# Moving the softmax-denominator gather and reciprocal from the attention pass into the self-message pass, and dropping an edge-pass tile

A Trainium2 kernel in raw Bass, reviewed for correctness before it was run.

## The reference

~~~python
import numpy as np
import jax
import jax.numpy as jnp
def _softmax(x, axis=-1):
    return jax.nn.softmax(x, axis=axis)
def _gelu(x):
    return jax.nn.gelu(x, approximate=True)
def _silu(x):
    return jax.nn.silu(x)
def _sigmoid(x):
    return jax.nn.sigmoid(x)
def _layernorm(x, axis=-1, eps=1e-05):
    m = jnp.mean(x, axis=axis, keepdims=True)
    v = jnp.var(x, axis=axis, keepdims=True)
    return (x - m) / jnp.sqrt(v + eps)
def _scatter_add(tgt, idx, src, axis=0):
    return tgt.at[idx].add(src)
def _segment_sum(src, seg, n):
    return jax.ops.segment_sum(src, seg, n)
kernel_name = 'mk_gps_d1_gnn_r8_bff0fb'
def setup_inputs(seed: int=0):
    np.random.seed(seed)
    _w = jnp.asarray
    def _rec_inputs():
        import jax
        import jax.numpy as jnp
        _gk = jax.random.key(seed)
        x = -0.0001126 + 1 * jax.random.normal(jax.random.fold_in(_gk, 1), (6250, 256), jnp.float32)
        src = jax.random.randint(jax.random.fold_in(_gk, 2), (200000,), 0, 6250, jnp.int32)
        dst = jax.random.randint(jax.random.fold_in(_gk, 3), (200000,), 0, 6250, jnp.int32)
        _o = jnp.argsort(dst, stable=True)
        src = src[_o]
        dst = dst[_o]
        return (x, src, dst)
    x, src, dst = _rec_inputs()
    def _L0_gnn_setup():
        import jax, jax.numpy as jnp
        import numpy as np
        N, IN_CH, HID, HEADS, OUT_CH, E = (3750, 256, 128, 4, 256, 60000)
        NEG_SLOPE = 0.2
        def gat_conv(x, W, a_src, a_dst, bias, src, dst, heads, out_ch, concat):
            n = x.shape[0]
            h = (x @ W).reshape(n, heads, out_ch)
            al_s = jnp.einsum('nhc,hc->nh', h, a_src)
            al_d = jnp.einsum('nhc,hc->nh', h, a_dst)
            logits = jax.nn.leaky_relu(al_s[src] + al_d[dst], NEG_SLOPE)
            m = jax.lax.stop_gradient(jax.ops.segment_max(logits, dst, num_segments=n))
            e = jnp.exp(logits - m[dst])
            denom = jax.ops.segment_sum(e, dst, num_segments=n)
            alpha = e / denom[dst]
            msg = h[src] * alpha[:, :, None]
            out = jax.ops.segment_sum(msg, dst, num_segments=n)
            out = out.reshape(n, heads * out_ch) if concat else out.mean(axis=1)
            return out + bias
        key = jax.random.key(seed)
        ks = jax.random.split(key, 12)
        s = lambda fin: 1.0 / np.sqrt(fin)
        return {'x': jax.random.normal(ks[0], (N, IN_CH), jnp.float32), 'edge_index': jax.random.randint(ks[1], (2, E), 0, N, jnp.int32), 'W1': jax.random.normal(ks[2], (IN_CH, HEADS * HID), jnp.float32) * s(IN_CH), 'a_src1': jax.random.normal(ks[3], (HEADS, HID), jnp.float32) * s(HID), 'a_dst1': jax.random.normal(ks[4], (HEADS, HID), jnp.float32) * s(HID), 'b1': jnp.zeros((HEADS * HID,), jnp.float32), 'prelu_w': jnp.asarray(0.25, jnp.float32), 'W2': jax.random.normal(ks[5], (HEADS * HID, OUT_CH), jnp.float32) * s(HEADS * HID), 'a_src2': jax.random.normal(ks[6], (1, OUT_CH), jnp.float32) * s(OUT_CH), 'a_dst2': jax.random.normal(ks[7], (1, OUT_CH), jnp.float32) * s(OUT_CH), 'b2': jnp.zeros((OUT_CH,), jnp.float32)}
    _L0_gnn_all = _L0_gnn_setup()
    _L0_gnn_in = {k: v for k, v in _L0_gnn_all.items() if k in ('W1', 'a_src1', 'a_dst1', 'b1', 'prelu_w', 'W2', 'a_src2', 'a_dst2', 'b2')}
    del _L0_gnn_all
    def _L0_mix_setup():
        import jax, jax.numpy as jnp
        import numpy as np
        import math
        EMBED = 256
        HEADS = 4
        HEAD_DIM = EMBED // HEADS
        OUT_DIM = 256
        LN_EPS = 1e-05
        def _qkv_init(key):
            spread = math.sqrt(3.0 / EMBED)
            gain, delta = (0.01, 0.01)
            w = jax.random.uniform(key, (EMBED, EMBED), minval=-spread, maxval=spread) * gain
            return w + delta * jnp.eye(EMBED, dtype=w.dtype)
        def _layer_norm(x, g, b):
            mu = jnp.mean(x, axis=-1, keepdims=True)
            var = jnp.mean(jnp.square(x - mu), axis=-1, keepdims=True)
            return (x - mu) * jax.lax.rsqrt(var + LN_EPS) * g + b
        def _split_heads(x, B, S):
            return x.reshape(B, S, HEADS, HEAD_DIM).transpose(0, 2, 1, 3)
        key = jax.random.key(seed)
        ks = jax.random.split(key, 6)
        seq = jax.random.normal(ks[0], (4, 1024, EMBED), dtype=jnp.float32)
        wq = _qkv_init(ks[1])
        wk = _qkv_init(ks[2])
        wv = _qkv_init(ks[3])
        bound = 1.0 / math.sqrt(EMBED)
        wo = jax.random.uniform(ks[4], (OUT_DIM, EMBED), minval=-bound, maxval=bound)
        bo = jax.random.uniform(ks[5], (OUT_DIM,), minval=-bound, maxval=bound)
        ln_k_g = jnp.ones((HEAD_DIM,), jnp.float32)
        ln_k_b = jnp.zeros((HEAD_DIM,), jnp.float32)
        ln_v_g = jnp.ones((HEAD_DIM,), jnp.float32)
        ln_v_b = jnp.zeros((HEAD_DIM,), jnp.float32)
        return {'seq': seq, 'wq': wq, 'wk': wk, 'wv': wv, 'wo': wo, 'bo': bo, 'ln_k_g': ln_k_g, 'ln_k_b': ln_k_b, 'ln_v_g': ln_v_g, 'ln_v_b': ln_v_b}
    _L0_mix_all = _L0_mix_setup()
    _L0_mix_in = {k: v for k, v in _L0_mix_all.items() if k in ('wq', 'wk', 'wv', 'wo', 'bo', 'ln_k_g', 'ln_k_b', 'ln_v_g', 'ln_v_b')}
    del _L0_mix_all
    def _L0_ffn_setup():
        import jax, jax.numpy as jnp
        import numpy as np
        TOP_K = 2
        key = jax.random.key(seed)
        ks = jax.random.split(key, 4)
        B, L, D, H, E = (8, 512, 256, 1024, 8)
        s = 0.02
        return {'x': jax.random.normal(ks[0], (B, L, D), jnp.float32), 'Wg': jax.random.normal(ks[1], (D, E), jnp.float32) * s, 'bg': jnp.zeros((E,), jnp.float32), 'W1': jax.random.normal(ks[2], (E, D, H), jnp.float32) * s, 'b1': jnp.zeros((E, H), jnp.float32), 'W2': jax.random.normal(ks[3], (E, H, D), jnp.float32) * s, 'b2': jnp.zeros((E, D), jnp.float32)}
    _L0_ffn_all = _L0_ffn_setup()
    _L0_ffn_in = {k: v for k, v in _L0_ffn_all.items() if k in ('Wg', 'bg', 'W1', 'b1', 'W2', 'b2')}
    del _L0_ffn_all
    return {'x': x, 'src': src, 'dst': dst, 'L0_gnn_W1': _L0_gnn_in['W1'], 'L0_gnn_a_src1': _L0_gnn_in['a_src1'], 'L0_gnn_a_dst1': _L0_gnn_in['a_dst1'], 'L0_gnn_b1': _L0_gnn_in['b1'], 'L0_gnn_prelu_w': _L0_gnn_in['prelu_w'], 'L0_gnn_W2': _L0_gnn_in['W2'], 'L0_gnn_a_src2': _L0_gnn_in['a_src2'], 'L0_gnn_a_dst2': _L0_gnn_in['a_dst2'], 'L0_gnn_b2': _L0_gnn_in['b2'], 'L0_mix_wq': _L0_mix_in['wq'], 'L0_mix_wk': _L0_mix_in['wk'], 'L0_mix_wv': _L0_mix_in['wv'], 'L0_mix_wo': _L0_mix_in['wo'], 'L0_mix_bo': _L0_mix_in['bo'], 'L0_mix_ln_k_g': _L0_mix_in['ln_k_g'], 'L0_mix_ln_k_b': _L0_mix_in['ln_k_b'], 'L0_mix_ln_v_g': _L0_mix_in['ln_v_g'], 'L0_mix_ln_v_b': _L0_mix_in['ln_v_b'], 'L0_ffn_Wg': _L0_ffn_in['Wg'], 'L0_ffn_bg': _L0_ffn_in['bg'], 'L0_ffn_W1': _L0_ffn_in['W1'], 'L0_ffn_b1': _L0_ffn_in['b1'], 'L0_ffn_W2': _L0_ffn_in['W2'], 'L0_ffn_b2': _L0_ffn_in['b2']}
def reference(x, src, dst, L0_gnn_W1, L0_gnn_a_src1, L0_gnn_a_dst1, L0_gnn_b1, L0_gnn_prelu_w, L0_gnn_W2, L0_gnn_a_src2, L0_gnn_a_dst2, L0_gnn_b2, L0_mix_wq, L0_mix_wk, L0_mix_wv, L0_mix_wo, L0_mix_bo, L0_mix_ln_k_g, L0_mix_ln_k_b, L0_mix_ln_v_g, L0_mix_ln_v_b, L0_ffn_Wg, L0_ffn_bg, L0_ffn_W1, L0_ffn_b1, L0_ffn_W2, L0_ffn_b2):
    import jax
    import jax.numpy as jnp
    def _L0_gnn_ref(x, edge_index, W1, a_src1, a_dst1, b1, prelu_w, W2, a_src2, a_dst2, b2):
        import jax, jax.numpy as jnp
        import numpy as np
        N, IN_CH, HID, HEADS, OUT_CH, E = (3750, 256, 128, 4, 256, 60000)
        NEG_SLOPE = 0.2
        def gat_conv(x, W, a_src, a_dst, bias, src, dst, heads, out_ch, concat):
            n = x.shape[0]
            h = (x @ W).reshape(n, heads, out_ch)
            al_s = jnp.einsum('nhc,hc->nh', h, a_src)
            al_d = jnp.einsum('nhc,hc->nh', h, a_dst)
            logits = jax.nn.leaky_relu(al_s[src] + al_d[dst], NEG_SLOPE)
            m = jax.lax.stop_gradient(jax.ops.segment_max(logits, dst, num_segments=n))
            e = jnp.exp(logits - m[dst])
            denom = jax.ops.segment_sum(e, dst, num_segments=n)
            alpha = e / denom[dst]
            msg = h[src] * alpha[:, :, None]
            out = jax.ops.segment_sum(msg, dst, num_segments=n)
            out = out.reshape(n, heads * out_ch) if concat else out.mean(axis=1)
            return out + bias
        n = x.shape[0]
        loop = jnp.arange(n, dtype=edge_index.dtype)
        src = jnp.concatenate([edge_index[0], loop])
        dst = jnp.concatenate([edge_index[1], loop])
        h = gat_conv(x, W1, a_src1, a_dst1, b1, src, dst, HEADS, HID, concat=True)
        h = jnp.where(h >= 0, h, prelu_w * h)
        z = gat_conv(h, W2, a_src2, a_dst2, b2, src, dst, 1, OUT_CH, concat=False)
        return z
    def _L0_mix_ref(seq, wq, wk, wv, wo, bo, ln_k_g, ln_k_b, ln_v_g, ln_v_b):
        import jax, jax.numpy as jnp
        import numpy as np
        import math
        EMBED = 256
        HEADS = 4
        HEAD_DIM = EMBED // HEADS
        OUT_DIM = 256
        LN_EPS = 1e-05
        def _qkv_init(key):
            spread = math.sqrt(3.0 / EMBED)
            gain, delta = (0.01, 0.01)
            w = jax.random.uniform(key, (EMBED, EMBED), minval=-spread, maxval=spread) * gain
            return w + delta * jnp.eye(EMBED, dtype=w.dtype)
        def _layer_norm(x, g, b):
            mu = jnp.mean(x, axis=-1, keepdims=True)
            var = jnp.mean(jnp.square(x - mu), axis=-1, keepdims=True)
            return (x - mu) * jax.lax.rsqrt(var + LN_EPS) * g + b
        def _split_heads(x, B, S):
            return x.reshape(B, S, HEADS, HEAD_DIM).transpose(0, 2, 1, 3)
        B, S, _ = seq.shape
        q = _split_heads(seq @ wq.T, B, S)
        k = _split_heads(seq @ wk.T, B, S)
        v = _split_heads(seq @ wv.T, B, S)
        k = _layer_norm(k, ln_k_g, ln_k_b)
        v = _layer_norm(v, ln_v_g, ln_v_b)
        kv = jnp.einsum('bhsd,bhse->bhde', k, v) / S
        ga = jnp.einsum('bhsd,bhde->bhse', q, kv)
        ga = ga.transpose(0, 2, 1, 3).reshape(B, S, EMBED)
        return ga @ wo.T + bo
    def _L0_ffn_ref(x, Wg, bg, W1, b1, W2, b2):
        import jax, jax.numpy as jnp
        import numpy as np
        TOP_K = 2
        B, L, D = x.shape
        E = W1.shape[0]
        xf = x.reshape(-1, D)
        gate_logits = xf @ Wg + bg
        top_w, top_i = jax.lax.top_k(gate_logits, TOP_K)
        top_w = jax.nn.softmax(top_w, axis=-1)
        w_dense = jnp.sum(jax.nn.one_hot(top_i, E, dtype=xf.dtype) * top_w[..., None], axis=1)
        out = jnp.zeros_like(xf)
        for e in range(E):
            h = jax.nn.gelu(xf @ W1[e] + b1[e], approximate=False)
            out = out + w_dense[:, e:e + 1] * (h @ W2[e] + b2[e])
        return out.reshape(B, L, D)
    edge_index = jnp.stack([src, dst])
    xn = _layernorm(x, axis=-1)
    x = x + _L0_gnn_ref(xn, edge_index, L0_gnn_W1, L0_gnn_a_src1, L0_gnn_a_dst1, L0_gnn_b1, L0_gnn_prelu_w, L0_gnn_W2, L0_gnn_a_src2, L0_gnn_a_dst2, L0_gnn_b2) + _L0_mix_ref(xn[None], L0_mix_wq, L0_mix_wk, L0_mix_wv, L0_mix_wo, L0_mix_bo, L0_mix_ln_k_g, L0_mix_ln_k_b, L0_mix_ln_v_g, L0_mix_ln_v_b)[0]
    x = x + _L0_ffn_ref(_layernorm(x, axis=-1)[None], L0_ffn_Wg, L0_ffn_bg, L0_ffn_W1, L0_ffn_b1, L0_ffn_W2, L0_ffn_b2)[0]
    return x
_drawn_inputs = setup_inputs
def setup_inputs(seed=0):
    import zlib
    import numpy as np
    out = dict(_drawn_inputs(seed))
    spreads = {'L0_gnn_b1': (0.0, 0.1),
     'L0_gnn_b2': (0.0, 0.1),
     'L0_mix_ln_k_g': (1.0, 0.6),
     'L0_mix_ln_k_b': (0.0, 0.8),
     'L0_mix_ln_v_g': (1.0, 0.6),
     'L0_mix_ln_v_b': (0.0, 0.8),
     'L0_ffn_bg': (0.0, 0.283),
     'L0_ffn_b1': (0.0, 0.308),
     'L0_ffn_b2': (0.0, 0.1)}
    factors = {'L0_gnn_a_dst1': 24.208,
     'L0_gnn_a_src2': 21.594,
     'L0_gnn_a_dst2': 64.0,
     'L0_mix_wq': 6.863,
     'L0_mix_wk': 7.263,
     'L0_mix_wv': 7.437,
     'L0_mix_wo': 6.791,
     'L0_mix_bo': 3.206}
    for name, (base, spread) in spreads.items():
        noise = np.random.default_rng([zlib.crc32(name.encode()), seed]).standard_normal(out[name].shape)
        drawn = base * np.exp(spread * noise) if base else spread * noise
        out[name] = jnp.asarray(drawn.astype(out[name].dtype))
    for name, factor in factors.items():
        out[name] = (out[name] * factor).astype(out[name].dtype)
    return out
~~~

## The kernel before

This version passed the check below.

Parts that the change does not touch are left out, as marked.

~~~python
from contextlib import ExitStack
import concourse.bass as bass
from concourse import mybir
ALU = mybir.AluOpType
ACT = mybir.ActivationFunctionType
F32 = mybir.dt.float32
I32 = mybir.dt.int32
BF16 = mybir.dt.bfloat16
AX_X = mybir.AxisListType.X
P = 128
N = 6250
D = 256
DK = D // P
NT = -(-N // P)
NP = NT * P
LAST = N - (NT - 1) * P
U = 7
TRIPS = NT // U
UPARTS = ((0, 4), (4, U))
assert TRIPS * U == NT
EDGES = 200000
TPS = 2
BLOCK_BITS = (P * TPS).bit_length() - 1
BLOCKS = -(-EDGES // (P * TPS))
C = BLOCKS * TPS
EP = C * P
HEADS1 = 4
F1 = 512
MIX_HEADS = 8
HD = 64
EPS = 1e-5
SLOPE = 0.2
BIG = 1e30
W = P
NW = NP // W
STEPS = BLOCKS + NW - 1
SJ = -(-STEPS // P)
SP = SJ * P
G = 2
RING = 6
SETS = 3
AHEAD = 2
ROW_TILES = -(-C // P)
GATHERS = 4
LANDINGS = 4
CHUNK = 4
FAR = 2.0 ** 100
OUT_OF_RANGE = 1 << 20
NEXP = 8
HID = 1024
TT = (2 * N + NEXP * (P - 1)) // P
SLOTS = TT * P
class Memory:
# ... lines 54 to 59 left out
    def sb(self, name, shape, dt=F32):
        return self.ctx.enter_context(self.nc.sbuf_tensor(f"{self.stage}_{name}", shape, dt))
    def ps(self, name, shape, dt=F32):
        return self.ctx.enter_context(self.nc.psum_tensor(f"{self.stage}_{name}", shape, dt))
    def swdge_sem(self, name):
        self.sems.append(self.program.enter_context(self.nc.semaphore(f"{self.stage}_{name}")))
        return self.sems[-1]
    def sem(self, name, starts=0):
        self.sems.append(self.ctx.enter_context(self.nc.semaphore(f"{self.stage}_{name}")))
# ... lines 69 to 81 left out
def part_of(j):
    return 0 if j < UPARTS[0][1] else 1
def spread(ap, axis, n):
    shape = list(ap.shape)
    return ap.unsqueeze(axis).to_broadcast(shape[:axis] + [n] + shape[axis:])
# ... lines 87 to 99 left out
def node_pass(nc, k, d):
    with ExitStack() as ctx:
# ... lines 102 to 148 left out
        XPARTS = [(c, min(c + 10, NT)) for c in range(0, NT, 10)]
# ... lines 150 to 179 left out
        WLOADS = 14
        m.clear_semaphores()
        with nc.Block() as block:
# ... lines 183 to 201 left out
            def _(act):
# ... lines 203 to 222 left out
                nc.scalar.activation(half[:, :], var[:, :], ACT.Sqrt, bias=eps[:, 0:1]).then_inc(root_done, 1)
                def copy_turned(t, j, done, copied):
                    act.wait_ge(done, t + 1)
                    nc.scalar.copy(xT[:, j % 2, :, :].rearrange("p k n -> p (k n)"), pT[:, j % 2, 0:D]).then_inc(copied, 1)
                with act.Fori(0, TRIPS) as i:
# ... lines 228 to 244 left out
            def _(dve):
# ... lines 246 to 286 left out
                dve.wait_ge(root_done, 1)
                nc.vector.reciprocal(rstd[:, :], half[:, :])
                nc.vector.tensor_scalar(var[:, :], var[:, :], EPS, None, ALU.add)
                dve.drain()
# ... lines 291 to 297 left out
                dve.drain()
                def norm(t, j, of, done):
                    nc.vector.tensor_scalar(xn[:, j, :], of, mean[:, bass.ds(t, 1)], rstd[:, bass.ds(t, 1)],
                                            ALU.subtract, ALU.mult).then_inc(done, 1)
                with dve.Fori(0, TRIPS) as i:
                    for j in range(U):
                        norm(i * U + j, j, x[:, i * U + j, :], normed)
                    for j in range(U):
# ... lines 306 to 314 left out
                        dve.wait_ge(rooted, t + 1)
                        nc.vector.reciprocal(srec[:, b, :], sroot[:, b, :])
                        dve.drain()
                        after(dve, kv_scaled, t)
# ... lines 319 to 343 left out
                with dve.Fori(0, TRIPS) as i:
                    norm2(i * U, 0)
                    norm2(i * U + 1, 1)
                    for j in range(U):
# ... lines 348 to 352 left out
                        nc.vector.tensor_tensor(x[:, t, :], pH[:, j % 2, 0:D], x[:, t, :], ALU.add).then_inc(base_ready, 1)
            @block.gpsimd
            def _(pool):
                pool.wait_ge(weights_ready, 1)
                with pool.Fori(0, TRIPS) as i:
                    for j in range(U):
                        t = i * U + j
                        after(pool, kv_normed, t + 1)
                        for s in range(2):
                            last = nc.gpsimd.tensor_tensor(
                                kvg[:, j % 2, s * D:(s + 1) * D].rearrange("p (h e) -> p h e", e=HD),
                                kvn[:, j % 2, s * D:(s + 1) * D].rearrange("p (h e) -> p h e", e=HD),
# ... lines 365 to 367 left out
                        after(pool, kv_used, i)
                        nc.gpsimd.tensor_tensor(kv[:, j, 0:D].rearrange("p (h e) -> p h e", e=HD),
                                                kvg[:, j % 2, 0:D].rearrange("p (h e) -> p h e", e=HD),
                                                spread(shifts[:, 0, :], 1, 4), ALU.add).then_inc(k_ready, 1)
            @block.tensor
            def _(pe):
# ... lines 374 to 380 left out
                nc.tensor.matmul(pS[:, 0:2, :].rearrange("p q n -> p (q n)"), zero[:, 0:P], zero[:, :], start=True, stop=False,
                                 skip_group_check=True)
                def turn(t, j, ready, done):
                    pe.wait_ge(ready, t + 1)
                    for kk in range(DK):
                        last = nc.tensor.transpose(pT[:, j % 2, kk * P:(kk + 1) * P], xn[:, j, kk * P:(kk + 1) * P],
                                                   k["ident"][:, :])
                    last.then_inc(done, 1)
                with pe.Fori(0, TRIPS) as i:
                    turn(i * U, 0, normed, turned)
# ... lines 391 to 444 left out
def edge_pass(nc, k, d):
    with ExitStack() as ctx:
        m = Memory(nc, ctx, "edge")
        tiles_leq = k["tiles_leq"]
        tile_i = m.sb("tile_i", [P, NT], I32)
        run_i = m.sb("run_i", [P, NT, P], I32)
        run_f = m.sb("run_f", [P, NT, P])
        rowend = m.sb("rowend", [P, NT])
        rowstart = m.sb("rowstart", [P, NT])
        tmp = m.sb("tmp", [P, NT])
        follow = m.sb("follow", [P, P])
        carry = m.sb("carry", [P, P])
        pick = m.sb("pick", [P, P])
        bound_i = m.sb("bound_i", [P, NW], I32)
        bound = m.sb("bound", [P, NW])
        window_i = m.sb("window_i", [P, NW], I32)
        window = m.sb("window", [P, NW])
        leq_w = m.sb("leq_w", [P, NW])
        at_window = m.sb("at_window", [P, SJ])
        etile = m.sb("etile", [P, SJ])
        over = m.sb("over", [P, SJ])
        lift = m.sb("lift", [P, SJ])
        offset_i = m.sb("offset_i", [P, SJ], I32)
        offset_f = m.sb("offset_f", [P, SJ])
        off_t = m.sb("off_t", [SJ, P], I32)
        src_i = m.sb("src_i", [P, SJ, TPS * P], I32)
        dst_i = m.sb("dst_i", [P, SJ, TPS * P], I32)
        src_f = m.sb("src_f", [P, SJ, TPS * P])
        dst_f = m.sb("dst_f", [P, SJ, TPS * P])
        pT = m.ps("pT", [P, 2, 4, P])
        pR = m.ps("pR", [P, 512])
        pO = m.ps("pO", [P, 512])
        tiles_ready = m.sem("tiles_ready")
        runs_in = m.swdge_sem("runs_in")
        masks_ready = m.sem("masks_ready")
        ends_ready = m.sem("ends_ready")
        starts_out = m.sem("starts_out")
        walk_ready = m.sem("walk_ready")
        rows_in = m.swdge_sem("rows_in")
        rows_ready = m.sem("rows_ready")
        turned = m.sem("turned")
        copied = m.sem("copied")
        offsets_turned = m.sem("offsets_turned")
        offsets_ready = m.sem("offsets_ready")
        offsets_out = m.sem("offsets_out")
        offsets_in = m.sem("offsets_in")
        QUADS = SJ * TPS // 2
        m.clear_semaphores()
        with nc.Block() as block:
            @block.sync
            def _(sp):
# ... lines 496 to 499 left out
                sp.wait_ge(offsets_in, 16)
            @block.gpsimd
            def _(pool):
                nc.gpsimd.memset(follow[:, :], 0.0)
                nc.gpsimd.memset(carry[:, :], 0.0)
                nc.gpsimd.memset(pick[:, :], 0.0)
                nc.gpsimd.iota(window_i[:, :], [[1, NW]], base=1, channel_multiplier=0)
                pool.drain()
                nc.gpsimd.affine_select(out=follow[:, :], in_=follow[:, :], compare_op=ALU.not_equal, fill=1.0,
                                        base=1, pattern=[[-1, P]], channel_multiplier=1)
                nc.gpsimd.affine_select(out=carry[:, :], in_=carry[:, :], compare_op=ALU.not_equal, fill=1.0,
                                        base=1 - P, pattern=[[-P, P]], channel_multiplier=1)
                nc.gpsimd.affine_select(out=pick[:, :], in_=pick[:, :], compare_op=ALU.not_equal, fill=1.0,
                                        base=1 - P, pattern=[[0, P]], channel_multiplier=1)
                nc.gpsimd.tensor_copy(window[:, :], window_i[:, :])
                pool.drain()
                pool.sem_inc(masks_ready, 1)
                pool.wait_ge(tiles_ready, 1)
                for t in range(NT):
                    pool.indirect_dma_start(run_i[:, t, :], None, d["dst"].rearrange("(c e) -> c e", e=P),
                                            bass.IndirectOffsetOnAxis(ap=tile_i[:, t:t + 1], axis=0)).then_inc(runs_in, 16)
                pool.wait_ge(walk_ready, 1)
                for j in range(SJ):
                    for to, of in ((src_i, d["src"]), (dst_i, d["dst"])):
                        pool.indirect_dma_start(to[:, j, :], None, of.rearrange("(c e) -> c e", e=TPS * P),
                                                bass.IndirectOffsetOnAxis(ap=k["etile_i"][:, j:j + 1], axis=0)).then_inc(rows_in, 16)
            @block.vector
            def _(dve):
# ... lines 528 to 540 left out
                dve.drain()
                nc.vector.tensor_tensor(k["no_edges"][:, :], rowstart[:, :], rowend[:, :], ALU.is_equal)
                nc.vector.tensor_scalar(tmp[:, :], rowend[:, :], -1.0, 0.0, ALU.add, ALU.max)
                nc.vector.tensor_scalar(bound_i[:, :], bound_i[:, :], BLOCK_BITS, None, ALU.arith_shift_right)
                dve.drain()
                nc.vector.tensor_copy(k["last_i"][:, :], tmp[:, :])
                nc.vector.scalar_tensor_tensor(out=rowstart[:, :], in0=k["no_edges"][:, :], scalar=float(OUT_OF_RANGE),
                                               in1=rowstart[:, :], op0=ALU.mult, op1=ALU.add)
                nc.vector.tensor_tensor(bound[:, :], bound_i[:, :], window[:, :], ALU.add)
                dve.drain()
                nc.vector.tensor_copy(k["start_i"][:, :], rowstart[:, :])
                for j in range(SJ):
                    nc.vector.tensor_scalar(leq_w[:, 0:NW - 1], bound[:, 0:NW - 1], k["node"][:, j:j + 1], 0.0, ALU.is_le,
                                            ALU.add, accum_out=at_window[:, j:j + 1])
                    dve.drain()
                nc.vector.tensor_tensor(etile[:, :], k["node"][:, 0:SJ], at_window[:, :], ALU.subtract)
                nc.vector.tensor_scalar(offset_f[:, :], at_window[:, :], float(W), None, ALU.mult)
                dve.drain()
# ... lines 559 to 565 left out
                dve.wait_ge(offsets_turned, 1)
                nc.vector.tensor_copy(off_t[:, :], pR[0:SJ, 0:P]).then_inc(offsets_ready, 1)
                dve.wait_ge(rows_in, 2 * 16 * SJ)
                nc.vector.tensor_copy(src_f[:, :, :], src_i[:, :, :])
                nc.vector.tensor_tensor(dst_f[:, :, :], dst_i[:, :, :], spread(lift[:, :], 2, TPS * P), ALU.subtract)
# ... lines 571 to 579 left out
            def _(pe):
# ... lines 581 to 585 left out
                pe.wait_ge(walk_ready, 1)
                nc.tensor.transpose(pR[0:SJ, 0:P], offset_f[:, :], k["ident"][:, :]).then_inc(offsets_turned, 1)
                pe.wait_ge(rows_ready, 1)
                for a in range(QUADS):
# ... lines 590 to 595 left out
def attention_pass(nc, k, d, layer, H, attn):
    with ExitStack() as ctx:
        m = Memory(nc, ctx, f"attn{layer}")
        LOOKED = ROW_TILES if H == 1 else 2 * CHUNK
        GROUPS = (C - LOOKED * P) // GATHERS if LOOKED < ROW_TILES else 0
        assert not GROUPS or LOOKED * P + GROUPS * GATHERS == C and P % LANDINGS == 0
        CHUNKS = [range(t, min(t + CHUNK, LOOKED)) for t in range(0, LOOKED, CHUNK)]
        NQ = len(CHUNKS)
        src_row = m.sb("src_row", [P, C], I32)
        part_i = m.sb("part_i", [P, C], I32)
        place_in_tile = m.sb("place_in_tile", [P, LOOKED * P], BF16)
        node_tile = m.sb("node_tile", [P, LOOKED * P], BF16)
        eye = m.sb("eye", [P, P], BF16)
        far = m.sb("far", [NT, H, NT], BF16)
        minus = m.sb("minus", [P, 1])
        index = m.sb("index", [P, LANDINGS, GATHERS], I32)
        landing = m.sb("landing", [P, LANDINGS, GATHERS, H])
        left = m.sb("left", [P, H, NT])
        table = m.sb("table", [P, 3, H, NT], BF16)
        one_hot = m.sb("one_hot", [P, 2, CHUNK * P], BF16)
        distance = m.sb("distance", [NT, 2, CHUNK * P], BF16)
        dst_row = m.sb("dst_row", [P, C], I32)
        dst_before = m.sb("dst_before", [P, C], I32)
        same = m.sb("same", [P, C])
        reset = m.sb("reset", [P, C])
# ... lines 621 to 624 left out
        target = m.sb("target", [P, C, 2 * H])
        node_in = m.sb("node_in", [P, NT, H])
        node_out = m.sb("node_out", [P, NT, 2 * H])
        logit = m.sb("logit", [P, NT, H])
        peak = m.sb("peak", [P, NT, H])
        through = m.sb("through", [P, 1])
# ... lines 631 to 643 left out
        index_seen = m.sem("index_seen")
        gathered = [m.swdge_sem(f"gathered{r}") for r in range(LANDINGS if GROUPS else 0)]
        landed = m.sem("landed", starts=LANDINGS)
        lookup_ready = m.sem("lookup_ready")
# ... lines 648 to 654 left out
        copied = m.sem("copied")
        rows_in = m.sem("rows_in")
        zero_ready = m.sem("zero_ready")
        zeros_stored = m.sem("zeros_stored")
        carry_in = m.sem("carry_in")
        carry_turned = m.sem("carry_turned")
        carry_scanned = m.sem("carry_scanned")
        carry_back = m.sem("carry_back")
        peaks_ready = m.sem("peaks_ready")
        peaks_stored = m.sem("peaks_stored")
        node_peaks_in = m.swdge_sem("node_peaks_in")
        self_ready = m.sem("self_ready")
        self_done = m.sem("self_done")
        node_ready = m.sem("node_ready")
        node_scattered = m.swdge_sem("node_scattered")
        target_in = m.sem("target_in")
        logits_ready = m.sem("logits_ready")
        weights_ready = m.sem("weights_ready")
        weights_stored = m.sem("weights_stored")
        sums_ready = m.sem("sums_ready")
        sums_stored = m.sem("sums_stored")
        node_sums_in = m.swdge_sem("node_sums_in")
        SCANS = [(H, True), (2 * H, False), (H, False)]
        def tile_edges(t):
            return min(P, C - t * P)
        def chunk_edges(q):
            return P * len(CHUNKS[q])
        def g_half(q):
            assert NQ % 2 == 0
            return q % 2
        def flat(ap):
            return ap.rearrange("p c h -> p (c h)")
        def dram_rows(ap):
            return ap.rearrange("(p c) h -> p (c h)", p=P)
        m.clear_semaphores()
        with nc.Block() as block:
            @block.sync
            def _(sp):
                if GROUPS:
                    sp.dma_start(d["terms"].rearrange("(t p) h -> p t h", p=P), attn[:, :, 0:H],
                                 allow_slow_non_contiguous=True).then_inc(terms_stored, 16)
                sp.dma_start(src_row[:, :], d["src"].rearrange("(p c) -> p c", p=P)).then_inc(rows_in, 16)
                sp.dma_start(dst_row[:, :], d["dst"].rearrange("(p c) -> p c", p=P)).then_inc(rows_in, 16)
# ... lines 698 to 701 left out
                sp.wait_ge(peaks_ready, 1)
                sp.dma_start(dram_rows(d["scanned"][H]), flat(scan[:, :, :])).then_inc(peaks_stored, 16)
                sp.wait_ge(node_scattered, 16 * NT)
                sp.dma_start(flat(target[:, :, :]), dram_rows(d["spread"][H])).then_inc(target_in, 16)
                sp.wait_ge(weights_ready, 1)
                sp.dma_start(dram_rows(d["weights"][H]), flat(term[:, :, :])).then_inc(weights_stored, 16)
                sp.wait_ge(sums_ready, 1)
                sp.dma_start(dram_rows(d["sums"][H]), flat(scan[:, :, :])).then_inc(sums_stored, 16)
                sp.wait_ge(weights_stored, 16)
                sp.wait_ge(sums_stored, 16)
            @block.scalar
            def _(act):
# ... lines 714 to 733 left out
                            for q in range(NQ):
                                distances(g * NQ + q, q)
                            take_gathered(g, r, i)
                            bring_index(g + LANDINGS, r)
                    for g in range(full * LANDINGS, GROUPS):
                        if g < P:
                            for q in range(NQ):
                                distances(g * NQ + q, q)
                        take_gathered(g, g % LANDINGS, g // LANDINGS)
                        if g + LANDINGS < GROUPS:
                            bring_index(g + LANDINGS, g % LANDINGS)
                else:
                    with act.Fori(0, P) as row:
                        for q in range(NQ):
                            distances(row * NQ + q, q)
                act.wait_ge(self_ready, 1)
                nc.scalar.activation(k["self_weight"][:, :, 0:H], logit[:, :, :], ACT.Exp).then_inc(self_done, 1)
                act.wait_ge(logits_ready, 1)
                nc.scalar.activation(flat(term[:, :, :]), flat(term[:, :, :]), ACT.Exp).then_inc(weights_ready, 1)
            @block.gpsimd
            def _(pool):
                def gather_last(table, done):
                    for t in range(NT):
                        pool.indirect_dma_start(node_in[:, t, :], None, table,
                                                bass.IndirectOffsetOnAxis(ap=k["last_i"][:, t:t + 1], axis=0)).then_inc(done, 16)
                def gather_terms(g, r):
                    pool.wait_ge(index_ready, g + 1)
                    pool.wait_ge(landed, g + 1)
                    pool.sem_inc(index_seen, 1)
                    for a in range(GATHERS):
                        pool.indirect_dma_start(landing[:, r, a, :], None, d["terms"],
                                                bass.IndirectOffsetOnAxis(ap=index[:, r, a:a + 1], axis=0)).then_inc(gathered[r], 16)
                if GROUPS:
                    pool.wait_ge(terms_stored, 16)
                    with pool.Fori(0, GROUPS // LANDINGS) as i:
                        for r in range(LANDINGS):
                            gather_terms(i * LANDINGS + r, r)
                    for g in range(GROUPS // LANDINGS * LANDINGS, GROUPS):
                        gather_terms(g, g % LANDINGS)
                pool.wait_ge(peaks_stored, 16)
                gather_last(d["scanned"][H], node_peaks_in)
                pool.wait_ge(node_ready, 1)
                pool.wait_ge(zeros_stored, 16 * 2 * H)
                for t in range(NT):
                    pool.indirect_dma_start(d["spread"][H], bass.IndirectOffsetOnAxis(ap=k["start_i"][:, t:t + 1], axis=0),
                                            node_out[:, t, :], None, bounds_check=EP - 1, oob_is_err=False
                                            ).then_inc(node_scattered, 16)
                pool.wait_ge(sums_stored, 16)
                gather_last(d["sums"][H], node_sums_in)
            @block.tensor
            def _(pe):
                def spread_row(row, g, q):
                    n, first = chunk_edges(q), CHUNKS[q][0] * P
                    pe.wait_ge(one_hot_ready, g + 1)
                    pe.wait_ge(distance_ready, g + 1)
                    nc.tensor.matmul(pPlace[:, g_half(q), 0:n], eye[:, bass.ds(row, 1)].to_broadcast([P, P]),
                                     place_in_tile[:, first:first + n], start=True, stop=True)
                    nc.tensor.matmul(pTile[0:NT, g_half(q), 0:n], eye[:, bass.ds(row, 1)].to_broadcast([P, NT]),
                                     node_tile[:, first:first + n], start=True, stop=True).then_inc(spread_out, 1)
                def pick(g, q):
                    pe.wait_ge(one_hot_ready, g + 3)
                    pe.wait_ge(distance_ready, g + 3)
                    pe.wait_ge(reduced, g + 1)
                    for t in CHUNKS[q]:
                        u = t % CHUNK
                        edges = slice(u * P, (u + 1) * P)
                        to = pTerm[:, g_half(q), u // 2, u % 2 * H * NT:(u % 2 + 1) * H * NT]
                        nc.tensor.matmul(to, distance[:, g_half(q), edges], far[:, :, :].rearrange("p h t -> p (h t)"),
                                         start=True, stop=False)
                        for part in range(3):
                            last = nc.tensor.matmul(to, one_hot[:, g_half(q), edges],
                                                    table[:, part, :, :].rearrange("p h t -> p (h t)"),
                                                    start=False, stop=(part == 2))
                    last.then_inc(picked, 1)
# ... lines 808 to 832 left out
            def _(dve):
# ... lines 834 to 852 left out
                for part in range(3):
                    nc.vector.tensor_copy(table[:, part, :, :], left[:, :, :])
                    dve.drain()
                    nc.vector.tensor_tensor(left[:, :, :], left[:, :, :], table[:, part, :, :], ALU.subtract)
                    dve.drain()
                dve.sem_inc(lookup_ready, 1)
# ... lines 859 to 898 left out
                def run_scan(r, of, to):
# ... lines 900 to 920 left out
                    dve.drain()
                def leaky(ap):
                    nc.vector.scalar_tensor_tensor(out=ap, in0=ap, scalar=SLOPE, in1=ap, op0=ALU.mult, op1=ALU.max)
                    dve.drain()
                run_scan(0, lambda h: term[:, :, h], lambda h: scan[:, :, h])
                dve.sem_inc(peaks_ready, 1)
                dve.wait_ge(node_peaks_in, 16 * NT)
                nc.vector.scalar_tensor_tensor(out=peak[:, :, :], in0=spread(k["no_edges"][:, :], 2, H), scalar=-BIG,
                                               in1=node_in[:, :, :], op0=ALU.mult, op1=ALU.add)
                nc.vector.tensor_tensor(logit[:, :, :], attn[:, :, 0:H], attn[:, :, H:2 * H], ALU.add)
                dve.drain()
                nc.vector.tensor_tensor(peak[:, :, :], peak[:, :, :], attn[:, :, 0:H], ALU.max)
                dve.drain()
                nc.vector.tensor_tensor(peak[:, :, :], peak[:, :, :], attn[:, :, H:2 * H], ALU.add)
                dve.drain()
                leaky(logit[:, :, :])
                leaky(peak[:, :, :])
                nc.vector.tensor_tensor(logit[:, :, :], logit[:, :, :], peak[:, :, :], ALU.subtract).then_inc(self_ready, 1)
                nc.vector.tensor_copy(node_out[:, :, 0:H], attn[:, :, H:2 * H])
                nc.vector.tensor_copy(node_out[:, :, H:2 * H], peak[:, :, :])
                dve.drain()
                dve.sem_inc(node_ready, 1)
                dve.wait_ge(target_in, 16)
                run_scan(1, lambda h: target[:, :, h], lambda h: target[:, :, h])
                nc.vector.tensor_tensor(term[:, :, :], term[:, :, :], target[:, :, 0:H], ALU.add)
                dve.drain()
                leaky(term[:, :, :])
                nc.vector.tensor_tensor(term[:, :, :], term[:, :, :], target[:, :, H:2 * H], ALU.subtract).then_inc(logits_ready, 1)
                dve.wait_ge(weights_ready, 1)
                run_scan(2, lambda h: term[:, :, h], lambda h: scan[:, :, h])
                dve.sem_inc(sums_ready, 1)
                dve.wait_ge(node_sums_in, 16 * NT)
                nc.vector.tensor_scalar(logit[:, :, 0], k["no_edges"][:, :], -1.0, 1.0, ALU.mult, ALU.add)
                dve.drain()
                nc.vector.tensor_tensor(node_in[:, :, :], node_in[:, :, :], spread(logit[:, :, 0], 2, H), ALU.mult)
                dve.drain()
                nc.vector.tensor_tensor(node_in[:, :, :], node_in[:, :, :], k["self_weight"][:, :, 0:H], ALU.add)
                dve.drain()
                nc.vector.reciprocal(k["rdenom"][:, :, 0:H], node_in[:, :, :])
def weight_table(nc, k, d, layer, H):
    with ExitStack() as ctx:
        m = Memory(nc, ctx, f"table{layer}")
        rows = m.sb("rows", [P, SJ, TPS * P * H])
        turned = m.sb("turned", [P, 2, P, TPS, H])
        pT = m.ps("pT", [P, 2, TPS, 4, P])
        rows_in = m.swdge_sem("rows_in")
        done = m.sem("done")
        copied = m.sem("copied")
        stored = [m.sem("stored0"), m.sem("stored1")]
        m.clear_semaphores()
        with nc.Block() as block:
            @block.gpsimd
            def _(pool):
                for j in range(SJ):
                    pool.indirect_dma_start(rows[:, j, :], None, d["weights"][H].rearrange("(c e) h -> c (e h)", e=TPS * P),
                                            bass.IndirectOffsetOnAxis(ap=k["etile_i"][:, j:j + 1], axis=0)).then_inc(rows_in, 16)
            @block.tensor
            def _(pe):
                pe.wait_ge(rows_in, 16 * SJ)
                for j in range(SJ):
                    if j >= 2:
                        pe.wait_ge(copied, j - 1)
                    for u in range(TPS):
                        for h in range(H):
                            last = nc.tensor.transpose(pT[:, j % 2, u, h, :],
                                                       rows[:, j, u * P * H:(u + 1) * P * H].rearrange("p (e h) -> p h e", h=H)[:, h, :],
                                                       k["ident"][:, :])
                    last.then_inc(done, 1)
            @block.vector
            def _(dve):
                for j in range(SJ):
                    dve.wait_ge(done, j + 1)
                    if j >= 2:
                        dve.wait_ge(stored[j % 2], 16 * (j // 2))
                    for u in range(TPS):
                        last = nc.vector.tensor_copy(turned[:, j % 2, :, u, :], pT[:, j % 2, u, 0:H, :].rearrange("p h s -> p s h"))
                    last.then_inc(copied, 1)
            @block.sync
            def _(sp):
                for j in range(SJ):
                    sp.wait_ge(copied, j + 1)
                    sp.dma_start(d["step_weights"][H][:, j * P * TPS * H:(j + 1) * P * TPS * H],
                                 turned[:, j % 2, :, :, :].rearrange("p s u h -> p (s u h)")).then_inc(stored[j % 2], 16)
                sp.wait_ge(stored[0], 16 * (-(-SJ // 2)))
                sp.wait_ge(stored[1], 16 * (SJ // 2))
def self_messages(nc, k, d, layer, H, F, acc, table):
    NB = F // P
    with ExitStack() as ctx:
        m = Memory(nc, ctx, f"self{layer}")
        rows = m.sb("rows", [P, U, F])
        diag = m.sb("diag", [P, 2, H, P])
        pM = m.ps("pM", [P, 2, 512])
        rows_in = [m.sem("rows_in0"), m.sem("rows_in1")]
        diag_ready = m.sem("diag_ready")
        multiplied = m.sem("multiplied", starts=U)
        copied = m.sem("copied", starts=1)
        m.clear_semaphores()
        with nc.Block() as block:
            @block.sync
            def _(sp):
                with sp.Fori(0, TRIPS) as i:
                    for s, (lo, hi) in enumerate(UPARTS):
                        sp.wait_ge(multiplied, i * U + hi)
                        sp.dma_start(rows[:, lo:hi, :], table.rearrange("(t p) c -> p t c", p=P)[:, bass.ds(i * U + lo, hi - lo), :]
                                     ).then_inc(rows_in[s], 16)
            @block.vector
            def _(dve):
                with dve.Fori(0, TRIPS) as i:
                    for j in range(U):
                        t = i * U + j
                        dve.wait_ge(multiplied, i * U + max(j - 1, 0) + U)
                        nc.vector.tensor_tensor(diag[:, j % 2, :, :], spread(k["ident"][:, :], 1, H),
                                                spread(k["self_weight"][:, t, 0:H], 2, P), ALU.mult).then_inc(diag_ready, 1)
            @block.tensor
            def _(pe):
                with pe.Fori(0, TRIPS) as i:
                    for j in range(U):
                        t = i * U + j
                        pe.wait_ge(rows_in[part_of(j)], 16 * (i + 1))
                        pe.wait_ge(diag_ready, t + 1)
                        after(pe, copied, i * U + max(j - 1, 0))
                        for b in range(NB):
                            last = nc.tensor.matmul(pM[:, j % 2, b * P:(b + 1) * P], rows[:, j, b * P:(b + 1) * P],
                                                    diag[:, j % 2, b % H, :], start=True, stop=True)
                        last.then_inc(multiplied, 1)
            @block.scalar
            def _(act):
                with act.Fori(0, TRIPS) as i:
                    for j in range(U):
                        t = i * U + j
                        act.wait_ge(multiplied, t + 1 + U)
                        nc.scalar.copy(acc[:, 0:NB, bass.ds(t * P, P)],
                                       pM[:, j % 2, 0:F].rearrange("p (b n) -> p b n", n=P)).then_inc(copied, 1)
def message_pass(nc, k, d, layer, H, F, acc, table):
    NB = F // P
    GROUPS = -(-STEPS // G)
    WTRIPS = -(-(GROUPS - AHEAD) // RING)
    HV = H if H == 1 else H - 1
    GT = G * TPS
    assert (WTRIPS * RING + AHEAD) * G <= SP and AHEAD <= SETS and 2 * SETS == RING
    with ExitStack() as ctx:
        m = Memory(nc, ctx, f"walk{layer}")
        index = m.sb("index", [P, RING, G, TPS], I32)
        rows = m.sb("rows", [P, RING, GT, F])
        stepw = m.sb("stepw", [P, 2, SETS * GT * H])
# ... lines 1066 to 1069 left out
        index_seen = m.sem("index_seen")
        rows_in = [m.swdge_sem(f"rows_in{r}") for r in range(RING)]
        stepw_in = [m.sem("stepw_in0"), m.sem("stepw_in1")]
        hit_ready = m.sem("hit_ready")
# ... lines 1074 to 1084 left out
        with nc.Block() as block:
# ... lines 1086 to 1100 left out
            def _(act):
# ... lines 1102 to 1116 left out
                else:
# ... lines 1118 to 1123 left out
                    for r in range(AHEAD):
                        place_last_head(WTRIPS * RING + r, r, WTRIPS)
            @block.gpsimd
            def _(pool):
                def gather(q, r, trip):
                    pool.wait_ge(index_ready, q + 1)
                    pool.sem_inc(index_seen, 1)
                    for a in range(G):
                        for u in range(TPS):
                            pool.indirect_dma_start(rows[:, r, a * TPS + u, :], None, table,
                                                    bass.IndirectOffsetOnAxis(ap=index[:, r, a, u:u + 1], axis=0)
                                                    ).then_inc(rows_in[r], 16)
                loop(pool, gather)
# ... lines 1137 to 1184 left out
def finish_layer1(nc, k, d, acc):
    NB = F1 // P
    with ExitStack() as ctx:
# ... lines 1188 to 1215 left out
        with nc.Block() as block:
# ... lines 1217 to 1239 left out
            def _(dve):
# ... lines 1241 to 1249 left out
                def diagonal(i, t, j):
                    after(dve, spread_out, i * U + max(j - 1, 0))
                    nc.vector.tensor_tensor(diag[:, j % 2, :, :], spread(k["ident"][:, :], 1, HEADS1),
                                            spread(k["rdenom"][:, t, :], 2, P), ALU.mult).then_inc(diag_ready, 1)
                def normalise(t, j):
                    b = j % 2
# ... lines 1256 to 1582 left out
def expert_pass(nc, k, d):
    HC = HID // P
    RX = 3
    SX = 5
    UE = RX * SX
    ETRIPS = TT // UE
# ... lines 1589 to 1792 left out
def build_program(nc, d, until=99):
    with ExitStack() as ctx:
# ... lines 1795 to 1807 left out
        def scratch(name, shape, dt=F32):
            return nc.dram_tensor(f"s_{name}", shape, dt, kind="Internal").ap()
# ... lines 1810 to 1828 left out
        with nc.sbuf_tensor("acc1", [P, F1 // P, NP], F32) as acc:
# ... lines 1830 to 1836 left out
        with nc.sbuf_tensor("acc2", [P, DK, NP], F32) as acc:
# ... lines 1838 to 1865 left out
def kernel(**inputs):
# ... lines 1867 to 1871 left out
    d = {n[3:-5]: nc.dram_tensor(n, a.shape, mybir.dt.from_np(a.dtype), kind="ExternalInput").ap()
         for n, a in arrays.items()}
    d["out"] = nc.dram_tensor("out_dram", (N, D), F32, kind="ExternalOutput").ap()
# ... lines 1875 to 1877 left out
~~~

## The change

The last gather of an attention layer fetches each node's sum of exponentials. VectorE then masks nodes without edges, adds the self weight and takes the reciprocal into `k["rdenom"]`. The change does this in `self_messages`, where the Pool queue was idle, so the 49 indirect DMAs overlap the self-message loop instead of extending the attention pass. `attention_pass` now ends once weights and sums are stored, and the tile `offset_i` is removed from `edge_pass`.

~~~diff
--- before.py
+++ after.py
@@ -463,9 +463,8 @@
         at_window = m.sb("at_window", [P, SJ])
         etile = m.sb("etile", [P, SJ])
         over = m.sb("over", [P, SJ])
         lift = m.sb("lift", [P, SJ])
-        offset_i = m.sb("offset_i", [P, SJ], I32)
         offset_f = m.sb("offset_f", [P, SJ])
         off_t = m.sb("off_t", [SJ, P], I32)
         src_i = m.sb("src_i", [P, SJ, TPS * P], I32)
         dst_i = m.sb("dst_i", [P, SJ, TPS * P], I32)
@@ -672,9 +671,8 @@
         weights_ready = m.sem("weights_ready")
         weights_stored = m.sem("weights_stored")
         sums_ready = m.sem("sums_ready")
         sums_stored = m.sem("sums_stored")
-        node_sums_in = m.swdge_sem("node_sums_in")
         SCANS = [(H, True), (2 * H, False), (H, False)]
         def tile_edges(t):
             return min(P, C - t * P)
         def chunk_edges(q):
@@ -751,12 +749,8 @@
                 act.wait_ge(logits_ready, 1)
                 nc.scalar.activation(flat(term[:, :, :]), flat(term[:, :, :]), ACT.Exp).then_inc(weights_ready, 1)
             @block.gpsimd
             def _(pool):
-                def gather_last(table, done):
-                    for t in range(NT):
-                        pool.indirect_dma_start(node_in[:, t, :], None, table,
-                                                bass.IndirectOffsetOnAxis(ap=k["last_i"][:, t:t + 1], axis=0)).then_inc(done, 16)
                 def gather_terms(g, r):
                     pool.wait_ge(index_ready, g + 1)
                     pool.wait_ge(landed, g + 1)
                     pool.sem_inc(index_seen, 1)
@@ -770,17 +764,17 @@
                             gather_terms(i * LANDINGS + r, r)
                     for g in range(GROUPS // LANDINGS * LANDINGS, GROUPS):
                         gather_terms(g, g % LANDINGS)
                 pool.wait_ge(peaks_stored, 16)
-                gather_last(d["scanned"][H], node_peaks_in)
+                for t in range(NT):
+                    pool.indirect_dma_start(node_in[:, t, :], None, d["scanned"][H],
+                                            bass.IndirectOffsetOnAxis(ap=k["last_i"][:, t:t + 1], axis=0)).then_inc(node_peaks_in, 16)
                 pool.wait_ge(node_ready, 1)
                 pool.wait_ge(zeros_stored, 16 * 2 * H)
                 for t in range(NT):
                     pool.indirect_dma_start(d["spread"][H], bass.IndirectOffsetOnAxis(ap=k["start_i"][:, t:t + 1], axis=0),
                                             node_out[:, t, :], None, bounds_check=EP - 1, oob_is_err=False
                                             ).then_inc(node_scattered, 16)
-                pool.wait_ge(sums_stored, 16)
-                gather_last(d["sums"][H], node_sums_in)
             @block.tensor
             def _(pe):
                 def spread_row(row, g, q):
                     n, first = chunk_edges(q), CHUNKS[q][0] * P
@@ -948,16 +942,8 @@
                 nc.vector.tensor_tensor(term[:, :, :], term[:, :, :], target[:, :, H:2 * H], ALU.subtract).then_inc(logits_ready, 1)
                 dve.wait_ge(weights_ready, 1)
                 run_scan(2, lambda h: term[:, :, h], lambda h: scan[:, :, h])
                 dve.sem_inc(sums_ready, 1)
-                dve.wait_ge(node_sums_in, 16 * NT)
-                nc.vector.tensor_scalar(logit[:, :, 0], k["no_edges"][:, :], -1.0, 1.0, ALU.mult, ALU.add)
-                dve.drain()
-                nc.vector.tensor_tensor(node_in[:, :, :], node_in[:, :, :], spread(logit[:, :, 0], 2, H), ALU.mult)
-                dve.drain()
-                nc.vector.tensor_tensor(node_in[:, :, :], node_in[:, :, :], k["self_weight"][:, :, 0:H], ALU.add)
-                dve.drain()
-                nc.vector.reciprocal(k["rdenom"][:, :, 0:H], node_in[:, :, :])
 def weight_table(nc, k, d, layer, H):
     with ExitStack() as ctx:
         m = Memory(nc, ctx, f"table{layer}")
         rows = m.sb("rows", [P, SJ, TPS * P * H])
@@ -1008,8 +994,11 @@
     with ExitStack() as ctx:
         m = Memory(nc, ctx, f"self{layer}")
         rows = m.sb("rows", [P, U, F])
         diag = m.sb("diag", [P, 2, H, P])
+        sums = m.sb("sums", [P, NT, H])
+        some_edges = m.sb("some_edges", [P, NT])
+        sums_in = m.swdge_sem("sums_in")
         pM = m.ps("pM", [P, 2, 512])
         rows_in = [m.sem("rows_in0"), m.sem("rows_in1")]
         diag_ready = m.sem("diag_ready")
         multiplied = m.sem("multiplied", starts=U)
@@ -1022,16 +1011,29 @@
                     for s, (lo, hi) in enumerate(UPARTS):
                         sp.wait_ge(multiplied, i * U + hi)
                         sp.dma_start(rows[:, lo:hi, :], table.rearrange("(t p) c -> p t c", p=P)[:, bass.ds(i * U + lo, hi - lo), :]
                                      ).then_inc(rows_in[s], 16)
+            @block.gpsimd
+            def _(pool):
+                for t in range(NT):
+                    pool.indirect_dma_start(sums[:, t, :], None, d["sums"][H],
+                                            bass.IndirectOffsetOnAxis(ap=k["last_i"][:, t:t + 1], axis=0)).then_inc(sums_in, 16)
             @block.vector
             def _(dve):
                 with dve.Fori(0, TRIPS) as i:
                     for j in range(U):
                         t = i * U + j
                         dve.wait_ge(multiplied, i * U + max(j - 1, 0) + U)
                         nc.vector.tensor_tensor(diag[:, j % 2, :, :], spread(k["ident"][:, :], 1, H),
                                                 spread(k["self_weight"][:, t, 0:H], 2, P), ALU.mult).then_inc(diag_ready, 1)
+                nc.vector.tensor_scalar(some_edges[:, :], k["no_edges"][:, :], -1.0, 1.0, ALU.mult, ALU.add)
+                dve.drain()
+                dve.wait_ge(sums_in, 16 * NT)
+                nc.vector.tensor_tensor(sums[:, :, :], sums[:, :, :], spread(some_edges[:, :], 2, H), ALU.mult)
+                dve.drain()
+                nc.vector.tensor_tensor(sums[:, :, :], sums[:, :, :], k["self_weight"][:, :, 0:H], ALU.add)
+                dve.drain()
+                nc.vector.reciprocal(k["rdenom"][:, :, 0:H], sums[:, :, :])
             @block.tensor
             def _(pe):
                 with pe.Fori(0, TRIPS) as i:
                     for j in range(U):
~~~

## The check

The check is the build for the chip, then a run in the instruction-level simulator with its race detector on. The run must end, and the outputs must be finite and agree with the reference within bounds. The ways it can end:

A. it passes
B. a data race: two accesses to the same memory (SBUF, PSUM or DRAM) that nothing orders, a PSUM bank conflict among them
C. a semaphore race: a wait that different increments can meet, or an increment or clear that is not ordered with a wait and can change what the wait sees
D. deadlock or hang: instructions wait on each other for ever, whether the build finds the cycle, the simulator stops, or the run times out
E. NaN or inf turns up in an output or on the way
F. wrong values: finite, but they differ from the reference by more than the check allows
G. a read of memory that was never written or still holds another tile's data, or an access out of bounds
H. the build refuses the kernel: no space, an operand or instruction that the hardware rules do not allow, or a check of the builder such as low-precision accumulation
I. the chip stops the program with an error

## The review, before the run

**DRAM `d["sums"][H]` across passes.** SP writes it in `attention_pass` behind `sp.wait_ge(sums_ready, 1)`. The Pool gather used to wait on `sums_stored` in the same block and now runs in a later block with no such wait. SP still ends its stream with `sp.wait_ge(weights_stored, 16)` and `sp.wait_ge(sums_stored, 16)`, so the store has landed before the attention block can close. `weight_table` already depends on the same arrangement: its Pool gather reads `d["weights"][H]` with no local wait. The only pass seen that could fall between is `weight_table`, and it writes `d["step_weights"][H]`.

**Semaphore `sums_in`.** It is a `swdge_sem` created before `m.clear_semaphores()`, and its name carries the stage, so each layer has its own. Pool issues `NT` = 49 gathers of 16 each, which is 784. VectorE waits once for `16 * NT` = 784. Only the full total satisfies that wait, so an early completion of one DMA cannot stand in for another. The removed `node_sums_in` gave one such semaphore per layer too, so the program total is unchanged.

**Tile `sums` [P, NT, H].** Pool DMAs write every `sums[:, t, :]` for t in 0..48, on all 128 partitions. VectorE touches it only after the wait, so no element is read unwritten. The indices are `k["last_i"]`, clamped at zero by `ALU.max` in `edge_pass` and used unchanged for the earlier gather. The bytes may have belonged to `weight_table` tiles. That pass waits for its loads (`rows_in`) and for both store semaphores, and the block boundary separates the two passes.

**VectorE tail.** `some_edges` is written, then `dve.drain()`, then read. The multiply, add and reciprocal on `sums` each have a drain between them. `spread(some_edges[:, :], 2, H)` gives [P, NT, H], as `spread(logit[:, :, 0], 2, H)` did. The formula is the same: sum times (1 − no_edges), plus self weight, then reciprocal. Numerics do not move.

**`k["rdenom"]` lifetime.** The visible reader is the `diagonal` step in `finish_layer1`. The self pass fills `acc` with plain copies before messages are added, so it must precede `message_pass` and the finish. The layer-2 write also falls in a later pass than the layer-1 reader.

**Deadlock.** The Pool stream in `self_messages` waits for nothing. VectorE reaches its new wait only after all 49 `diag` products. TensorE, ScalarE and SP depend on `diag_ready`, `multiplied` and `copied`, none of which depends on the tail. In the attention pass no remaining wait depended on the removed increments: `node_peaks_in` still receives 49×16, and `node_scattered` is unchanged.

**Attention tiles.** `node_in` and `logit` lose their second use, which only removes hazards. `gather_last` had two callers; one is inlined and the other moved.

**Space.** With `acc1` at 4×6272×4 = 100352 bytes per partition, the pass holds `rows` 14336 and `diag` 4096. It adds `sums` 784 and `some_edges` 196 before padding. `message_pass` already holds 49152 bytes of `rows` alone beside the same accumulator. PSUM is untouched.

**Hardware rules.** The new DMAs are SBUF-destination gathers on the Pool queue, in the form already used. All new VectorE operands are fp32 SBUF tiles starting at partition 0.

**Least trusted place.** Removing `offset_i` is the least certain step, because a few lines of `edge_pass` between the `offset_f` product and `offsets_turned` are not shown. The visible path goes from `offset_f` through the transpose into `off_t`, an I32 tile filled by `tensor_copy`. An integer copy of `offset_f` therefore has no visible purpose. Next in doubt is the unseen call order in `build_program`, but `self_weight` and `acc` constrain it.

Chances: A 0.91, B 0.03, C 0.01, D 0.01, E 0.005, F 0.01, G 0.01, H 0.01, I 0.005.
Forecast: A.

## The result

The version passed the check.

## Which parts matter

Each of these was run through the same check:

- the change without its part at lines 676 to 758 (from `node_sums_in = m.swdge_sem("node_sums_in")`) of the kernel before: passed the check
- the change without its part at lines 1026 to 1034 (from `@block.vector`) of the kernel before: read memory that it had not written, or went out of bounds ("RuntimeError: Attempt to read data for sbuf tensor all_rdenom (id: 23) accessed memory that's uninitialized")

## Why

The pass has to hold in four places. The moved gather must see a finished store, the tail must see finished gathers, `k["rdenom"]` must be written before its readers, and the removed names must have no remaining use.

**The store before the gather.** `d["sums"][H]` is written on the sync queue after `sp.wait_ge(sums_ready, 1)`. The deleted line `pool.wait_ge(sums_stored, 16)` had ordered the gather behind that store. What remains is the sync engine's last line in the same pass, `sp.wait_ge(sums_stored, 16)`. It keeps that engine's stream from ending before the store has landed. The gather now sits in a later pass's block, as the gather from `d["weights"][H]` in `weight_table` already did. If that last wait had gone too, no wait on `sums_stored` would have been left. That slip was not run.

**The gathers before the tail.** Pool issues one indirect DMA per tile. With N = 6250, NT is 49, so `sums_in` ends at 49 × 16 = 784, which is the value in `dve.wait_ge(sums_in, 16 * NT)`. The Trainium skill's page "DMA: Bandwidth & Descriptors" says that only the full count means all data has landed. A smaller count could let VectorE read part of `sums` before it arrives; that was not run. The semaphore is created before `m.clear_semaphores()`, is used once per pass, and carries the layer's stage in its name.

**The tail itself.** `some_edges` is written and drained before the multiply. A `dve.drain()` stands after the multiply and after the add. The arithmetic is unchanged: sum times (1 − `no_edges`), plus the self weight, then the reciprocal. Only the temporaries differ, since `sums` and `some_edges` replace `node_in` and `logit[:, :, 0]`.

**The reader of the result.** The run without the part at lines 1026 to 1034 failed with "Attempt to read data for sbuf tensor all_rdenom (id: 23) accessed memory that's uninitialized". By its lines, that part holds the new Pool block and the VectorE tail. The old code in `attention_pass` was still deleted in that run, so nothing wrote the reciprocal. Hence the moved code is the only writer left for what that read needs, and a later read depends on it. Deleting the old computation without adding the new one is the slip this run shows. The message does not name the reading instruction; `diagonal` in `finish_layer1` is a visible reader.

**The leftovers.** The run without the part at lines 676 to 758 still passed. That part removes `node_sums_in` and the helper `gather_last`. With their last uses moved or inlined elsewhere, keeping them leaves an unused semaphore and an uncalled function, so this part is tidying. The removal of `offset_i` was part of the full change, which built and passed.

**No cycle.** Pool waits on nothing in `self_messages`. The VectorE tail stands after the loop that feeds `diag_ready`, so TensorE and ScalarE never need the tail in order to finish.

**What is not settled.** No run left out the gather alone, the tail alone, a drain or the sync wait. The mask is hardly exercised on real nodes: 200000 random edges over 6250 nodes average 32 per node, so a real node without edges is very unlikely. The order of passes in `build_program` and the mechanics of the block boundary are left out above.

## On a chip

The pass leaves open whether the boundary between passes holds Pool's gather behind the sync engine's final `sp.wait_ge(sums_stored, 16)` on silicon, since nothing shown gives that mechanism. By the Trainium skill's page "SBUF — State Buffer", VectorE instructions with two SBUF inputs, as in the self-message loop, contend with GpSimd reads of SBUF, and VectorE 2-port modes can block Pool from writing DMA descriptors. How far the gathers really overlap that loop is therefore a timing question that nothing shown settles.

## The review in hindsight

The forecast was right. The deciding step was noticing that the deleted Pool wait had a surviving counterpart: "SP still ends its stream with `sp.wait_ge(weights_stored, 16)` and `sp.wait_ge(sums_stored, 16)`". It was supported by the precedent of `weight_table` reading `d["weights"][H]` across the same kind of boundary. The count of 49 × 16 = 784 and the argument that the tail feeds no other engine closed the partial-arrival and deadlock suspicions.

The least trusted place, the removal of `offset_i`, turned out harmless. The review gave a visible reason for that, namely the path from `offset_f` through the transpose into `off_t`, and said that some lines there are not shown.

One check stayed thin. The review compared the mask formula with the old one and stopped there. It did not note that these inputs almost never contain a real node without edges, so a mistake in the mask could have escaped the comparison. The formula is in fact unchanged, so the forecast did not suffer.

## What to carry to other kernels

When work moves from one pass to a later one, find each wait that was deleted with it, name the line that still makes the producer finish before its pass ends, and find what holds the consumer's engine until that pass has ended. Then check that every value the old code produced still has a writer before its first reader: the run with the new code left out failed on an uninitialised `all_rdenom`. For DMA gathers, compare the full total of increments with the wait, because an intermediate count does not show which bytes have landed.
